# Row sums of the first query tile: new split of head pairs between TensorE and VectorE, and the SBUF placement of the sum buffers and Q staging slots

A Trainium2 kernel in raw Bass for eight cores, reviewed for correctness before it was run.

## The reference

~~~python
import numpy as np
import jax
import jax.numpy as jnp
def _softmax(x, axis=-1):
    return jax.nn.softmax(x, axis=axis)
def _gelu(x):
    return jax.nn.gelu(x, approximate=True)
def _silu(x):
    return jax.nn.silu(x)
def _sigmoid(x):
    return jax.nn.sigmoid(x)
def _layernorm(x, axis=-1, eps=1e-5):
    m = jnp.mean(x, axis=axis, keepdims=True)
    v = jnp.var(x, axis=axis, keepdims=True)
    return (x - m) / jnp.sqrt(v + eps)
def _scatter_add(tgt, idx, src, axis=0):
    return tgt.at[idx].add(src)
def _segment_sum(src, seg, n):
    return jax.ops.segment_sum(src, seg, n)
kernel_name = 'mk_sandwich_d1_jaxref_1024_84814b'
def setup_inputs(seed: int = 0):
    np.random.seed(seed)
    _w = jnp.asarray
    def _L0_attn_setup():
        import jax, jax.numpy as jnp
        import numpy as np
        HIDDEN = 1024
        HEADS = 16
        HEAD_DIM = HIDDEN // HEADS
        SCALE = HEAD_DIM ** (-0.5)
        EPS = 1e-06
        key = jax.random.key(seed)
        k1, k2, k3, k4, k5 = jax.random.split(key, 5)
        B, S = (2, 2048)
        std = HIDDEN ** (-0.5)
        return {'x': jax.random.normal(k1, (B, S, HIDDEN), dtype=jnp.float32), 'Wq': jax.random.normal(k2, (HIDDEN, HIDDEN), dtype=jnp.float32) * std, 'Wk': jax.random.normal(k3, (HIDDEN, HIDDEN), dtype=jnp.float32) * std, 'Wv': jax.random.normal(k4, (HIDDEN, HIDDEN), dtype=jnp.float32) * std, 'Wo': jax.random.normal(k5, (HIDDEN, HIDDEN), dtype=jnp.float32) * std}
    _L0_attn_in = _L0_attn_setup()
    def _L0_ffn_setup():
        import jax, jax.numpy as jnp
        import numpy as np
        D_IN, D_HID = (1024, 4096)
        def _ternary(key, shape):
            return jax.random.randint(key, shape, -1, 2).astype(jnp.float32)
        def _tlin(x, w, s):
            return jnp.einsum('bsi,oi->bso', x, w) * s
        key = jax.random.key(seed)
        ks = jax.random.split(key, 12)
        inv = lambda fan: 1.0 / np.sqrt(fan).astype(np.float32)
        return {'x': jax.random.normal(ks[0], (4, 2048, D_IN), dtype=jnp.float32), 'w1_w': _ternary(ks[1], (D_HID, D_IN)), 'w1_s': jax.random.uniform(ks[2], (D_HID,), dtype=jnp.float32) * inv(D_IN), 'w2_w': _ternary(ks[3], (D_HID, D_IN)), 'w2_s': jax.random.uniform(ks[4], (D_HID,), dtype=jnp.float32) * inv(D_IN), 'h1_w': _ternary(ks[5], (D_HID, D_HID)), 'h1_s': jax.random.uniform(ks[6], (D_HID,), dtype=jnp.float32) * inv(D_HID), 'h2_w': _ternary(ks[7], (D_HID, D_HID)), 'h2_s': jax.random.uniform(ks[8], (D_HID,), dtype=jnp.float32) * inv(D_HID), 'w3_w': _ternary(ks[9], (D_IN, D_HID)), 'w3_s': jax.random.uniform(ks[10], (D_IN,), dtype=jnp.float32) * inv(D_HID)}
    _L0_ffn_in = _L0_ffn_setup()
    _d = {
        "L0_attn_x": _L0_attn_in["x"],
        "L0_attn_Wq": _L0_attn_in["Wq"],
        "L0_attn_Wk": _L0_attn_in["Wk"],
        "L0_attn_Wv": _L0_attn_in["Wv"],
        "L0_attn_Wo": _L0_attn_in["Wo"],
        "L0_ffn_w1_w": _L0_ffn_in["w1_w"],
        "L0_ffn_w1_s": _L0_ffn_in["w1_s"],
        "L0_ffn_w2_w": _L0_ffn_in["w2_w"],
        "L0_ffn_w2_s": _L0_ffn_in["w2_s"],
        "L0_ffn_h1_w": _L0_ffn_in["h1_w"],
        "L0_ffn_h1_s": _L0_ffn_in["h1_s"],
        "L0_ffn_h2_w": _L0_ffn_in["h2_w"],
        "L0_ffn_h2_s": _L0_ffn_in["h2_s"],
        "L0_ffn_w3_w": _L0_ffn_in["w3_w"],
        "L0_ffn_w3_s": _L0_ffn_in["w3_s"],
    }
    _x0 = _d["L0_attn_x"]
    _d["L0_attn_x"] = jax.random.normal(jax.random.fold_in(jax.random.key(seed), 1), (2, 8192, 1024), dtype=_x0.dtype)
    del _x0
    return _d
def reference(L0_attn_x, L0_attn_Wq, L0_attn_Wk, L0_attn_Wv, L0_attn_Wo, L0_ffn_w1_w, L0_ffn_w1_s, L0_ffn_w2_w, L0_ffn_w2_s, L0_ffn_h1_w, L0_ffn_h1_s, L0_ffn_h2_w, L0_ffn_h2_s, L0_ffn_w3_w, L0_ffn_w3_s):
    def _L0_attn_ref(x, Wq, Wk, Wv, Wo):
        import jax, jax.numpy as jnp
        import numpy as np
        HIDDEN = 1024
        HEADS = 16
        HEAD_DIM = HIDDEN // HEADS
        SCALE = HEAD_DIM ** (-0.5)
        EPS = 1e-06
        B, S, H = x.shape
        def proj(W):
            y = jnp.einsum('bsh,oh->bso', x, W)
            return y.reshape(B, S, HEADS, HEAD_DIM).transpose(0, 2, 1, 3)
        q, k, v = (proj(Wq), proj(Wk), proj(Wv))
        scores = jnp.einsum('bhqd,bhkd->bhqk', q, k) * SCALE
        w = jax.nn.sigmoid(scores)
        w = w / (w.sum(axis=-1, keepdims=True) + EPS)
        out = jnp.einsum('bhqk,bhkd->bhqd', w, v)
        out = out.transpose(0, 2, 1, 3).reshape(B, S, H)
        return jnp.einsum('bsh,oh->bso', out, Wo)
    def _L0_ffn_ref(x, w1_w, w1_s, w2_w, w2_s, h1_w, h1_s, h2_w, h2_s, w3_w, w3_s):
        import jax, jax.numpy as jnp
        import numpy as np
        D_IN, D_HID = (1024, 4096)
        def _ternary(key, shape):
            return jax.random.randint(key, shape, -1, 2).astype(jnp.float32)
        def _tlin(x, w, s):
            return jnp.einsum('bsi,oi->bso', x, w) * s
        h = jax.nn.silu(_tlin(x, w1_w, w1_s)) * _tlin(x, w2_w, w2_s)
        h = jax.nn.gelu(_tlin(h, h1_w, h1_s), approximate=False)
        h = jax.nn.gelu(_tlin(h, h2_w, h2_s), approximate=False)
        return _tlin(h, w3_w, w3_s)
    x = L0_attn_x
    x = x + _layernorm(_L0_attn_ref(_layernorm(x, axis=-1), L0_attn_Wq, L0_attn_Wk, L0_attn_Wv, L0_attn_Wo), axis=-1)
    x = x + _layernorm(_L0_ffn_ref(_layernorm(x, axis=-1), L0_ffn_w1_w, L0_ffn_w1_s, L0_ffn_w2_w, L0_ffn_w2_s, L0_ffn_h1_w, L0_ffn_h1_s, L0_ffn_h2_w, L0_ffn_h2_s, L0_ffn_w3_w, L0_ffn_w3_s), axis=-1)
    return x
~~~

## The kernel before

This version passed the check below.

Parts that the change does not touch are left out, as marked.

~~~python
import numpy as np
from contextlib import ExitStack
import concourse.bass as bass
import concourse.mybir as mybir
from concourse.bass_utils import run_bass_kernel_spmd
F32 = mybir.dt.float32
BF16 = mybir.dt.bfloat16
AF = mybir.ActivationFunctionType
ALU = mybir.AluOpType
D, NH, DH, NCD, DHID, NCH = 1024, 16, 64, 8, 4096, 32
S_ALL, T_OWN = 8192, 2048
QT = 512
NQT = T_OWN // QT
BLK = 512
NBLK = S_ALL // BLK
NKC = S_ALL // 128
CK = 1024
NCK = S_ALL // CK
EPS_LN = 1e-5
EPS_ATT = 1e-6
ATT_SCALE = DH ** -0.5
INV_SQRT2 = 0.7071067811865476
WO0, W12_0, H1_0, H2_0, W3_0, NWB = 0, 2, 18, 50, 82, 90
ENGS = ("pe", "act", "dve", "sy", "gp")
class Item:
    def __init__(self, cost, fn, blk=None, last=False):
        self.w, self.fn, self.blk, self.last = cost, fn, blk, last
class Builder:
    def __init__(self):
        self.nc = bass.Bass("TRN2", target_bir_lowering=False)
        self.ctx = ExitStack()
        self.streams = {e: [] for e in ENGS}
        self.sems, self.cnt = {}, {}
        self.waited = {e: {} for e in ENGS}
    def sem(self, name):
        self.sems[name] = self.ctx.enter_context(self.nc.semaphore(name))
        self.cnt[name] = 0
        return name
    def emit(self, eng, fn, waits=(), inc=None, n=1):
        need = {}
        for s, v in waits:
            if v > self.waited[eng].get(s, 0):
                need[s] = max(v, need.get(s, 0))
        self.waited[eng].update(need)
        wl = [(self.sems[s], v) for s, v in need.items()]
        if inc is None:
            inc = eng
        self.cnt[inc] += n
        h = self.sems[inc]
        def closure(e, fn=fn, wl=wl, h=h, n=n):
            for hw, v in wl:
                e.wait_ge(hw, v)
            fn(e).then_inc(h, n)
        self.streams[eng].append(closure)
        return (inc, self.cnt[inc])
    def dma(self, eng, dst, src, sem, waits=()):
        return self.emit(eng, lambda e: e.dma_start(dst, src), waits, inc=sem, n=16)
    def act(self, out, in_, func, waits, **more):
        return self.emit("act", lambda e: e.activation(out, in_, func, **more), waits)
    def now(self, *engs):
        return [(s, self.cnt[s]) for s in engs if self.cnt[s] > 0]
    def put_off(self, ticks, fn):
        if ticks:
            self.steps.append((self.ticks + ticks, fn))
        else:
            fn()
    def tick(self):
        self.ticks += 1
        due = [fn for t, fn in self.steps if t <= self.ticks]
        self.steps = [(t, fn) for t, fn in self.steps if t > self.ticks]
        for fn in due:
            fn()
    def place(self, name, cols, dtype, off_kb, parts=128):
        off = int(off_kb * 1024)
        t = self.nc.alloc_sbuf_tensor_at(name, [parts, cols], dtype, offset=self.base + off)
        return t
    def tensors(self):
        nc = self.nc
        def din(n, s):
            return nc.dram_tensor(n, s, F32, kind="ExternalInput").ap()
        self.xT = din("xT", [NBLK, 128, NCD * BLK])
        self.xr = din("xr", [NKC, 128, D])
        self.wqkv = {n: din(n, [128, NCD * D]) for n in ("wq", "wk", "wv")}
        self.wb = din("wb", [NWB, 128, 4096])
        self.s1, self.s2 = din("s1", [128, NCH]), din("s2", [128, NCH])
        self.hs1, self.hs2 = din("hs1", [128, NCH]), din("hs2", [128, NCH])
        self.s3 = din("s3", [128, NCD])
        self.ident = din("ident", [128, 128])
        self.out = nc.dram_tensor("out", [NQT, NCD, 128, QT], F32, kind="ExternalOutput").ap()
        self.K_sc = nc.dram_tensor("K_sc", [NCD, 128, S_ALL], BF16).ap()
        self.V_sc = nc.dram_tensor("V_sc", [NCD, 128, S_ALL], BF16).ap()
        self.Q_sc = nc.dram_tensor("Q_sc", [NQT, NCD, 128, QT], BF16).ap()
        self.y1_sc = nc.dram_tensor("y1_sc", [NQT, NCD, 128, QT], F32).ap()
        self.slab = self.ctx.enter_context(nc.sbuf_tensor("slab", [128, 207 * 1024], mybir.dt.uint8))
        self.base = nc.sbuf_base - 207 * 1024
        P = self.place
        o = 0.0
        self.wtil = [P(f"wtil{i}", 2048, BF16, o + 4 * i) for i in range(3)]
        o += 12
        self.acc = [P(f"acc{i}", 1024, F32, o + 4 * i) for i in range(2)]
        o += 8
        self.rhi, self.rlo = P("rhi", 1024, BF16, o), P("rlo", 1024, BF16, o + 2)
        o += 4
        self.otmp, self.rec = P("otmp", 512, F32, o), P("rec", 512, F32, o + 2)
        o += 4
        self.obuf = P("obuf", NCD * QT, BF16, o)
        o += 8
        self.qring = [P(f"qring{i}", QT, BF16, o + i) for i in range(2)]
        o += 2
        small = o
        def sm(name, cols, dtype=F32):
            nonlocal small
            t = P(name, cols, dtype, small)
            small += -(-cols * (4 if dtype == F32 else 2) // 32) * 32 / 1024
            return t
        self.onesb = sm("onesb", 128, BF16)
        self.onesf = sm("onesf", 128)
        self.idt = sm("idt", 128)
        self.rk, self.rv = sm("rk", NKC), sm("rv", NKC)
        self.s1b, self.s2b = sm("s1b", NCH), sm("s2b", NCH)
        self.hs1b, self.hs2b = sm("hs1b", NCH), sm("hs2b", NCH)
        self.he1, self.he2 = sm("he1", NCH), sm("he2", NCH)
        self.hh1, self.hh2 = sm("hh1", NCH), sm("hh2", NCH)
        self.s3b = sm("s3b", 8)
        self.epsl = sm("epsl", 8)
        self.mva = sm("mva", 2 * NKC)
        self.bns = [sm(f"bns{i}", 12) for i in range(2)]
        self.dg = [sm(f"dg{i}", 128) for i in range(2)]
        o = 43.0
        assert small <= o, small
        b = o
        self.wf = {}
        self.wbf = {n: P(n + "b", NCD * D, BF16, b + 16 * i) for i, n in enumerate(("wq", "wk", "wv"))}
        self.xTb = [P(f"xTb{i}", NCD * BLK, BF16, b + 48 + 8 * i) for i in range(2)]
        self.xrb = [P(f"xrb{i}", D, F32, b + 64 + 4 * i) for i in range(2)]
        self.kblk = [P(f"kblk{i}", NCD * BLK, BF16, b + 72 + 8 * i) for i in range(2)]
        self.vblk = [P(f"vblk{i}", NCD * BLK, BF16, b + 88 + 8 * i) for i in range(2)]
        self.oacc = P("oacc", NCD * QT, F32, b + 104)
        self.rsacc = P("rsacc", NCD // 2 * 1024, F32, b + 120)
        self.rs64 = P("rs64", NCD // 2 * QT, F32, b + 136)
        self.q0 = P("q0", NCD * QT, BF16, b + 152)
        self.qst = [P("qst0", QT, BF16, b + 160), P("qst1", QT, BF16, b + 163)]
        self.Rb = [P("Rb0", QT, F32, b + 161), P("Rb1", QT, F32, 24)]
        self.stgB = P("stgB", NCD * D, F32, b + 88)
        self.stgA = P("stgA", NCD * D, F32, b + 120)
        self.io = [P(f"io{i}", QT, F32, b + 2 * i) for i in range(4)]
        self.y1b = P("y1b", NCD * QT, BF16, b + 8)
        self.ln2 = P("ln2", NCD * QT, BF16, b + 8)
        self.wring = [P(f"wring{i}", 4096, BF16, b + 16 + 8 * i) for i in range(3)]
        self.tmp = [P(f"tmp{i}", QT, F32, b + 40 + 2 * i) for i in range(4)]
        self.asq = P("asq", NCD * 2 * QT, BF16, b + 48)
        self.y1 = P("y1", NCD * QT, F32, b + 48)
        self.kring = [P(f"kring{i}", CK, BF16, b + 64 + 2 * i) for i in range(4)]
        self.fb1 = P("fb1", NCH * QT, BF16, b + 72)
        self.fb2 = P("fb2", NCH * QT, BF16, b + 104)
        self.f = P("f", NCD * QT, BF16, b + 104)
        self.fsq = P("fsq", NCD * QT, BF16, b + 112)
        self.tmp += [P(f"tmp{i}", QT, F32, b + 136 + 2 * (i - 4)) for i in (4, 5)]
        self.y1sq = [P(f"y1sq{i}", QT, BF16, b + (140 + i if i < 4 else 156 + i)) for i in range(NCD)]
        self.vring = [P(f"vring{i}", CK, BF16, b + 144 + 2 * i) for i in range(4)]
        self.lnm = [P(f"lnm{i}", QT, F32, b + 152 + 2 * i) for i in range(2)]
        self.lnr = [P(f"lnr{i}", QT, F32, b + 156 + 2 * i) for i in range(2)]
        self.rsx = P("rsx", QT, F32, b + 154)
        self.xs = [P(f"xs{i}", QT, F32, b + (64 if i < 4 else 136) + 2 * i) for i in range(NCD)]
        self.qst8 = [P(f"qst8_{i}", QT, BF16, 12 + i) for i in range(8)]
        ps = lambda n, c: self.ctx.enter_context(nc.psum_tensor(n, [128, c], F32))
        self.psS = ps("psS", 2048)
        self.psO = ps("psO", 512)
        self.psF = [ps(f"psF{i}", 512) for i in range(3)]
    def semaphores(self):
        names = ["pe", "act", "dve", "gp", "ld_c", "ld_wf0", "ld_wf1", "ld_wf2", "ld_wf3", "ld_wv0", "ld_wv1", "ld_wv2",
                 "ld_wv3", "ld_wq0", "ld_wq1", "ld_wq2", "ld_wq3",
                 "ld_x0", "ld_x1", "ld_r0", "ld_r1", "ld_w0", "ld_w1", "ld_w2",
                 "ld_k0", "ld_k1", "ld_k2", "ld_k3", "ld_v0", "ld_v1", "ld_v2", "ld_v3", "ld_q0", "ld_q1",
                 "ld_i0", "ld_i1", "ld_i2", "ld_i3", "st_k0", "st_k1", "st_v0", "st_v1", "st_q0", "st_q1", "st_q2", "st_q3", "st_q4", "st_q5", "st_q6", "st_q7", "st_y",
                 "st_o0", "st_o1", "st_o2", "st_o3"]
        for s in names:
            self.sem(s)
    def bank(self):
        i = self.fq.pop(0)
        return i, self.f_free[i]
    def give(self, i, waits):
        self.f_free[i] = list(waits)
        self.fq.append(i)
    def tslot(self):
        i = self.tn % 6
        self.tn += 1
        return i, self.t_free[i]
    def start(self):
        E = self.emit
        self.fq, self.f_free = [0, 1, 2], [[], [], []]
        E("gp", lambda e: e.memset(self.onesb[:], 1.0))
        E("gp", lambda e: e.memset(self.onesf[:], 1.0))
        self.ones_ok = [E("gp", lambda e: e.memset(self.epsl[:], EPS_LN))]
        self.xfree = [[], []]
        self.load_x(0)
        toks = {}
        quarter = [slice(i * 2 * D, (i + 1) * 2 * D) for i in range(4)]
        toks["wk"] = [self.dma("sy", self.stgA[:, sl], self.wqkv["wk"][:, sl], f"ld_wf{i}")
                      for i, sl in enumerate(quarter)]
        self.rfree = [[], []]
        self.xr_tok = {}
        for t in range(2):
            self.load_r(t)
        toks["wv"] = [self.dma("sy", self.stgB[:, sl], self.wqkv["wv"][:, sl], f"ld_wv{i}")
                      for i, sl in enumerate(quarter)]
        for src, dst in ((self.s1, self.s1b), (self.s2, self.s2b), (self.hs1, self.hs1b),
                         (self.hs2, self.hs2b), (self.ident, self.idt)):
            self.dma("sy", dst[:], src, "ld_c")
        self.c_ok = [self.dma("sy", self.s3b[:], self.s3, "ld_c")]
        self.w_ok["wk"] = self.fold(self.stgA, self.wbf["wk"], toks["wk"], 0)
        for t in range(2):
            self.stats_tile(t)
        toks["wq"] = [self.dma("sy", self.stgA[:, sl], self.wqkv["wq"][:, sl], f"ld_wq{i}", self.w_ok["wk"])
                      for i, sl in enumerate(quarter)]
        self.load_x(1, toks["wv"][-1:])
        items = self.proj_items(0)
        for it in items[:6]:
            it.fn()
        for t in range(2, 4):
            self.stats_tile(t)
        self.w_ok["wv"] = self.fold(self.stgB, self.wbf["wv"], toks["wv"], 1)
        self.stats_rows(0, 4)
        for it in items[6:8]:
            it.fn()
        self.vfree = [list(self.w_ok["wv"]), list(self.w_ok["wv"])]
        for i, it in enumerate(items[8:16]):
            it.fn()
            if i == 1:
                for r in items[16:19]:
                    r.fn()
            if i == 3:
                self.w_ok["wq"] = self.fold(self.stgA, self.wbf["wq"], toks["wq"], 0)
        for i, it in enumerate(items[19:]):
            it.fn()
            if i % 2:
# ... lines 237 to 259 left out
    def load_x(self, b, waits=()):
        p = b % 2
        src = self.xT[b if b < NBLK else b - NBLK + 2]
        self.xtok[b] = self.dma("gp", self.xTb[p][:], src, f"ld_x{p}", self.xfree[p] + list(waits))
    def load_r(self, t):
        p = t % 2
        self.xr_tok[t] = self.dma("sy", self.xrb[p][:], self.xr[t], f"ld_r{p}", self.rfree[p])
    def stats_tile(self, t):
        p = t % 2
        E = self.emit
# ... lines 270 to 284 left out
    def proj_items(self, pos):
        E = self.emit
        p = pos % 2
        b = pos if pos < NBLK else pos - NBLK + 2
        items = []
        x = self.xTb[p]
        def k_item(oc):
            bk, fw = self.bank()
            def mm(e):
# ... lines 294 to 296 left out
                return i
            t = E("pe", mm, [self.xtok[pos], self.w_ok["wk"][oc // 2]] + fw)
            kb = self.kblk[p][:, oc * BLK:(oc + 1) * BLK]
            if pos == 0:
                d = self.act(kb, self.psF[bk][:], AF.Copy, [t])
            else:
# ... lines 303 to 307 left out
                src = bass.AP(self.kblk[p], 0, [[NCD * BLK, 128], [BLK, NCD], [1, BLK]])
                self.k_st[b] = self.dma("sy", dst, src, f"st_k{p}", [d])
        def v_item(tk, oh):
            bk, fw = self.bank()
            tg = b * 4 + tk
            def mm(e):
                for ic in range(NCD):
                    i = e.matmul(self.psF[bk][:], x[:, ic * BLK + tk * 128: ic * BLK + tk * 128 + 128],
                                 self.wbf["wv"][:, ic * D + oh * 512: ic * D + oh * 512 + 512],
                                 start=(ic == 0), stop=(ic == NCD - 1))
                return i
            t = E("pe", mm, [self.xtok[pos], self.w_ok["wv"][2 * oh + 1]] + fw)
            dst = bass.AP(self.vblk[p], (oh * 4) * BLK + tk * 128, [[NCD * BLK, 128], [BLK, 4], [1, 128]])
            src = bass.AP(self.psF[bk], 0, [[512, 128], [128, 4], [1, 128]])
            a = self.act(dst, src, AF.Copy, [t] + self.vfree[p] + self.r_ok[tg], scale=self.rv[:, tg:tg + 1])
            self.give(bk, [a])
            if (tk, oh) == (3, 1):
                self.v_ok[b] = [a]
                dst = bass.AP(self.V_sc.tensor, b * BLK, [[S_ALL, 128], [128 * S_ALL, NCD], [1, BLK]])
                src = bass.AP(self.vblk[p], 0, [[NCD * BLK, 128], [BLK, NCD], [1, BLK]])
                self.v_st[b] = self.dma("sy", dst, src, f"st_v{p}", [a])
                if b >= 2:
                    self.x_done(pos)
        Rb = self.Rb[pos % 2]
        rst = {}
        def r_diag(j):
            tg = b * 4 + j
            i = j % 2
            rst[j] = E("dve", lambda e: e.tensor_scalar_mul(self.dg[i][:], self.idt[:], self.rv[:, tg:tg + 1]),
                       self.c_ok + self.r_ok[tg] + self.dg_free[i])
        def r_mm(j, fw):
            i, bk = j % 2, rst["bk"]
            t = E("pe", lambda e: e.matmul(self.psF[bk][:, j * 128:(j + 1) * 128], self.onesf[:], self.dg[i][:],
                                           start=True, stop=True), [rst[j]] + self.ones_ok + fw)
            self.dg_free[i] = [t]
            return t
        def r_a():
            r_diag(0)
            r_diag(1)
        def r_b():
            rst["bk"], fw = self.bank()
            r_mm(0, fw)
            r_mm(1, fw)
            r_diag(2)
            r_diag(3)
        def r_c():
            r_mm(2, [])
            t = r_mm(3, [])
            a = self.act(Rb[:], self.psF[rst["bk"]][:], AF.Copy, [t] + self.rb_free[pos % 2])
            self.give(rst["bk"], [a])
            self.rb_ok[pos % 2] = [a]
        def q_item(oc):
            bk, fw = self.bank()
            def mm(e):
                for ic in range(NCD):
                    i = e.matmul(self.psF[bk][:], self.wbf["wq"][:, ic * D + oc * 128: ic * D + oc * 128 + 128],
                                 x[:, ic * BLK:(ic + 1) * BLK], start=(ic == 0), stop=(ic == NCD - 1))
                return i
            t = E("pe", mm, [self.xtok[pos], self.w_ok["wq"][oc // 2]] + fw)
            if b == 0:
                d = E("dve", lambda e: e.tensor_mul(self.q0[:, oc * QT:(oc + 1) * QT], self.psF[bk][:], Rb[:]),
                      [t] + self.rb_ok[pos % 2])
                self.q0_ok = [d]
            else:
                i = oc % 2 if pos < NBLK else oc
                dst = (self.qst if pos < NBLK else self.qst8)[i]
                d = E("dve", lambda e: e.tensor_mul(dst[:], self.psF[bk][:], Rb[:]),
                      [t] + self.rb_ok[pos % 2] + self.qst_free[i])
                self.qst_free[i] = [self.dma("sy", self.Q_sc[b, oc], dst[:], f"st_q{i}", [d])]
            self.give(bk, [d])
            self.rb_free[pos % 2] = [d]
            if oc == NCD - 1:
                self.q_done = [t]
                self.x_done(pos)
        if pos < NBLK:
            for oc in range(NCD):
                items.append(Item(8, lambda oc=oc: k_item(oc)))
            for tk in range(4):
                for oh in range(2):
                    items.append(Item(8, lambda tk=tk, oh=oh: v_item(tk, oh)))
        if pos < 2 or pos >= NBLK:
            items += [Item(0, r_a), Item(0, r_b), Item(0, r_c)]
            for oc in range(NCD):
                items.append(Item(8, lambda oc=oc: q_item(oc)))
        return items
    def x_done(self, b):
        self.xfree[b % 2] = self.now("pe")
        if b + 2 < NBLK + 2:
            self.load_x(b + 2)
    def att_batch(self, kt, koff, k_w, vt, voff, v_w, q_ap, q_w, kcg, first, last, add, done, evac=None,
                  rs=None):
        E = self.emit
        rs = rs or (first, last)
        w = self.wn % 3
        self.wn += 1
        sig = []
        for j in range(2):
            def mm(e, j=j):
                for h in range(2):
                    i = e.matmul(self.psS[:, j * 1024 + h * 512: j * 1024 + h * 512 + 512],
                                 kt[h * 64:h * 64 + 64, koff + j * 128: koff + j * 128 + 128],
                                 q_ap[h * 64:h * 64 + 64], start=True, stop=True)
                return i
            t = E("pe", mm, k_w + q_w + self.s_free[j])
            a = self.act(self.wtil[w][:, j * 1024:(j + 1) * 1024], self.psS[:, j * 1024:(j + 1) * 1024], AF.Sigmoid,
                         [t] + self.w_free[w] + self.r_ok[kcg + j], scale=self.rk[:, kcg + j:kcg + j + 1])
            self.s_free[j] = [a]
            sig.append(a)
        s_tok = t
        prev, self.pend = self.pend, None
        if prev is not None:
            prev()
        def pv():
            def mm(e):
                for j in range(2):
                    for h in range(2):
                        i = e.matmul(self.psO[h * 64:h * 64 + 64, :],
                                     vt[:, voff + j * 128 + h * 64: voff + j * 128 + h * 64 + 64],
                                     self.wtil[w][:, j * 1024 + h * 512: j * 1024 + h * 512 + 512],
                                     start=(first and j == 0), stop=(last and j == 1))
                    if add is None:
                        for h in range(2):
                            i = e.matmul(self.psF[bk][h * 64:h * 64 + 64, :], self.onesb[:, 0:64],
                                         self.wtil[w][:, j * 1024 + h * 512: j * 1024 + h * 512 + 512],
                                         start=(rs[0] and j == 0), stop=(rs[1] and j == 1))
                return i
            fw = []
            if add is None:
                if rs[0]:
# ... lines 437 to 439 left out
            if evac is not None:
                evac(t)
            d = None
            if add is not None:
                d = add(self.wtil[w], sig)
            self.w_free[w] = [t] + ([d] if d else [])
            done(t, d)
        self.pend = pv
        return s_tok
    def att_close(self):
        prev, self.pend = self.pend, None
        if prev is not None:
            prev()
    def adds(self, dst, fresh):
        def add(wt, sig):
            E = self.emit
            if fresh:
                return E("dve", lambda e: e.tensor_tensor(dst, wt[:, 0:1024], wt[:, 1024:2048], ALU.add),
                         [sig[1]] + self.acc_w)
            d = E("dve", lambda e: e.tensor_tensor(dst, dst, wt[:, 0:1024], ALU.add), [sig[0]] + self.now("dve"))
            return E("dve", lambda e: e.tensor_tensor(dst, dst, wt[:, 1024:2048], ALU.add), [sig[1], d])
        return add
    def normalise(self, hp, sums, s_w, o_src, o_w, more=None):
        E = self.emit
        st = {}
        def high():
            st["a"] = self.act(self.rhi[:], sums, AF.Copy, s_w + self.rh_free)
        def low():
            st["d"] = E("dve", lambda e: e.tensor_tensor(self.rlo[:], sums, self.rhi[:], ALU.subtract),
                        [st["a"]] + self.rh_free)
            self.acc_w = [st["a"], st["d"]]
        def total():
            bk, fw = self.bank()
            def mm(e):
                for h in range(2):
                    for s, r in enumerate((self.rhi, self.rlo)):
                        i = e.matmul(self.psF[bk][h * 64:h * 64 + 64, :], self.onesb[:, 0:64],
                                     r[:, h * 512:h * 512 + 512], start=(s == 0), stop=(s == 1))
                return i
            t = E("pe", mm, [st["a"], st["d"]] + fw)
            self.rh_free = [t]
            if more is None:
                r = E("dve", lambda e: e.tensor_scalar_add(self.rec[:], self.psF[bk][:], EPS_ATT),
                      [t] + self.rec_free)
            else:
                r = E("dve", lambda e: e.scalar_tensor_tensor(self.rec[:], self.psF[bk][:], EPS_ATT, more,
                                                              ALU.add, ALU.add), [t] + self.rec_free)
            self.give(bk, [r])
            st["r"] = r
        def divide():
            r = E("dve", lambda e: e.reciprocal(self.rec[:], self.rec[:]), [st["r"]])
            r = E("dve", lambda e: e.tensor_mul(self.obuf[:, hp * QT:(hp + 1) * QT], o_src, self.rec[:]),
                  [r] + o_w + self.ob_free)
            self.rec_free = [r]
            self.otmp_free = [r]
            self.ob_ok = [r]
            self.n_norm += 1
        for k, fn in enumerate((high, low, total, divide)):
            self.put_off(k + 1, fn)
    def att0_block(self, b):
        E = self.emit
        p = b % 2
        end = b == NBLK - 1
        for hp in range(NCD):
            on_pe = hp % 2 == 1
            dst = (self.rs64[:, hp // 2 * QT:(hp // 2 + 1) * QT] if on_pe else
                   self.rsacc[:, hp // 2 * 1024:(hp // 2 + 1) * 1024])
            o = self.oacc[:, hp * QT:(hp + 1) * QT]
            def plus(s, ps, t):
                if b == 0:
                    return E("dve", lambda e: e.tensor_copy(s, ps[:]), [t] + self.acc_w)
                return E("dve", lambda e: e.tensor_tensor(s, s, ps[:], ALU.add), [t])
            def evac(t, hp=hp, dst=dst, on_pe=on_pe, o=o, plus=plus):
                if end:
                    finish(t, hp, dst, on_pe, o, plus)
                    return
                self.o_free = [plus(o, self.psO, t)]
                if on_pe:
                    self.give(self.rs_bank, [plus(dst, self.psF[self.rs_bank], t)])
                if hp == NCD - 1:
                    self.vfree[p] = [t, self.v_st[b]]
            def done(t, d, hp=hp):
                if d is not None:
                    self.rs_tok[hp] = [d]
            def finish(t, hp, dst, on_pe, o, plus):
                bk = self.rs_bank
                if not on_pe:
                    def mm(e):
                        for h in range(2):
                            for s, r in enumerate((self.rhi, self.rlo)):
                                i = e.matmul(self.psF[bk][h * 64:h * 64 + 64, :], self.onesb[:, 0:64],
                                             r[:, h * 512:h * 512 + 512], start=False, stop=(s == 1))
                        return i
                    t2 = E("pe", mm, self.hl_ok)
                    self.rh_free = [t2]
                d = plus(o, self.psO, t)
                self.o_free = [d]
                if on_pe:
                    r = E("dve", lambda e: e.scalar_tensor_tensor(self.rec[:], self.psF[bk][:], EPS_ATT, dst,
                                                                  ALU.add, ALU.add), [t] + self.rec_free)
                else:
                    r = E("dve", lambda e: e.tensor_scalar_add(self.rec[:], self.psF[bk][:], EPS_ATT),
                          [t2] + self.rec_free)
                self.give(bk, [r])
                r = E("dve", lambda e: e.reciprocal(self.rec[:], self.rec[:]), [r])
                r = E("dve", lambda e: e.tensor_mul(self.obuf[:, hp * QT:(hp + 1) * QT], o, self.rec[:]), [r, d])
                self.rec_free = [r]
                self.ob_ok = [r]
                self.n_norm += 1
            for g in range(2):
                if end and g == 0 and not on_pe:
                    a = self.act(self.rhi[:], dst, AF.Copy, self.rs_tok[hp] + self.rh_free)
                    d = E("dve", lambda e, dst=dst: e.tensor_tensor(self.rlo[:], dst, self.rhi[:], ALU.subtract),
                          [a] + self.rh_free)
                    self.hl_ok = [a, d]
                kc = b * 4 + g * 2
                add = None if on_pe or end else self.adds(dst, b == 0 and g == 0)
                t = self.att_batch(self.kblk[p], hp * BLK + g * 256, self.k_ok[b], self.vblk[p], hp * BLK + g * 256,
                                   self.v_ok[b], self.q0[:, hp * QT:(hp + 1) * QT], self.q0_ok, kc,
                                   g == 0, g == 1, add, done, evac if g == 1 else None,
                                   (g == 0, g == 1 and on_pe) if end else None)
                self.kfree[p] = [t, self.k_st[b]]
                yield
    def chunk_order(self):
        for q in range(1, NQT):
            for hp in range(NCD):
                for ck in range(NCK):
                    yield q, hp, ck
    def load_kv(self, kind):
        n = self.kvn[kind]
        if n >= len(self.chunks):
            return
        self.kvn[kind] += 1
        q, hp, ck = self.chunks[n]
        s = n % 4
        ring, src, free = ((self.kring, self.K_sc, self.kr_free) if kind == "k" else
# ... lines 576 to 578 left out
        w = free[s] + [st[b1], st[b1 - 1]]
        self.kv_tok[kind, n] = self.dma("sy", ring[s][:], src[hp, :, ck * CK:(ck + 1) * CK], f"ld_{kind}{s}", w)
    def load_q(self, n):
        if n >= (NQT - 1) * NCD:
            return
        q, hp = 1 + n // NCD, n % NCD
        self.q_tok[n] = self.dma("sy", self.qring[n % 2][:], self.Q_sc[q, hp], f"ld_q{n % 2}",
                                 self.qr_free[n % 2] + sum(self.qst_free, []))
    def att_rest(self, n_pe):
        n = 0
        for c, (q, hp, ck) in enumerate(self.chunks):
            qn = (q - 1) * NCD + hp
            s = c % 4
            acc = self.acc[qn % 2]
            for g in range(4):
                kc = ck * 8 + g * 2
                first, last = kc == 0, kc == NKC - 2
                on_pe, n = n < n_pe, n + 1
                def done(t, d, c=c, s=s, g=g, last=last, hp=hp, acc=acc, qn=qn, close=(n == n_pe)):
                    if close:
                        a = self.act(self.rsx[:], self.psF[self.rs_bank][:], AF.Copy, [t])
# ... lines 600 to 604 left out
                    if last:
                        a = self.act(self.otmp[:], self.psO[:], AF.Copy, [t] + self.otmp_free)
                        self.o_free = [a]
                        if qn == 0:
                            self.normalise(hp, acc[:], [d] + self.rsx_ok, self.otmp[:], [a], self.rsx[:])
                        else:
                            self.normalise(hp, acc[:], [d], self.otmp[:], [a])
                t = self.att_batch(self.kring[s], g * 256, [self.kv_tok["k", c]], self.vring[s], g * 256,
                                   [self.kv_tok["v", c]], self.qring[qn % 2][:], [self.q_tok[qn]], kc,
                                   first, last, None if on_pe else self.adds(acc[:], first or n == n_pe + 1), done,
                                   None, (first, n == n_pe))
                if g == 3:
# ... lines 617 to 637 left out
    def ln_items(self, a_of, sq_of, ready, k, lag, load):
        E = self.emit
# ... lines 640 to 674 left out
    def chain_items(self, q):
        E = self.emit
        items = []
        A = lambda c: self.asq[:, c * 1024: c * 1024 + 512]
        SQ = lambda c: self.asq[:, c * 1024 + 512: c * 1024 + 1024]
# ... lines 680 to 743 left out
        def all_y():
            while len(self.y_ok) < NCD:
                self.tick()
            return self.y_ok[NCD - 1]
# ... lines 748 to 766 left out
    def w12_items(self, q):
        E = self.emit
# ... lines 769 to 800 left out
    def h_items(self, q, which):
        E = self.emit
# ... lines 803 to 806 left out
        def item(oc, part):
# ... lines 808 to 834 left out
            def scaled():
# ... lines 836 to 840 left out
                (self.fb2_tok if which == 1 else self.fb1_tok)[oc] = [a]
            for k, fn in enumerate((erf, product, scaled)):
                self.put_off(k + 1, fn)
        for oc in range(NCH):
# ... lines 845 to 847 left out
    def w3_items(self, q):
        E = self.emit
# ... lines 850 to 881 left out
    def final_items(self, q):
        E = self.emit
        F = lambda c: self.f[:, c * QT:(c + 1) * QT]
# ... lines 885 to 911 left out
    def merge(self, items, att, n):
        alike = not any(i.w for i in items)
        total = len(items) if alike else sum(i.w for i in items)
        done = made = 0
        for it in items:
# ... lines 917 to 922 left out
    def build(self):
# ... lines 924 to 944 left out
        todo = []
        for b in range(1, NBLK):
            items = self.proj_items(b)
            if b in spans:
# ... lines 949 to 952 left out
            if todo:
# ... lines 954 to 957 left out
                out = []
                for i, it in enumerate(items):
                    out.append(it)
                    lo, hi = i * len(st) // len(items), (i + 1) * len(st) // len(items)
                    out += st[lo:hi]
                items = out
            if b == NBLK - 1:
                kept = [self.proj_items(NBLK), self.proj_items(NBLK + 1)]
                for i, its in enumerate(kept):
                    for j in range(3):
                        items.insert(3 + 6 * i + 2 * j, its[j])
# ... lines 969 to 1001 left out
        order = []
        for it in chain[0] + sum(spans, []):
            if it.blk is not None and it.blk not in order:
                order.append(it.blk)
        self.w_order = order
        for _ in range(3):
            self.load_w()
        self.merge(kept[0][3:] + kept[1][3:], self.att0_block(NBLK - 1), 16)
        n_pe = 22
        att = self.att_rest(n_pe)
        for _ in range(2):
            next(att)
        p0 = self.now("pe", "act", "dve") + [self.k_st[NBLK - 1], self.k_st[NBLK - 2],
                                             self.v_st[NBLK - 1], self.v_st[NBLK - 2]] + sum(self.qst_free, [])
        self.asq_free = list(p0)
        self.t_free = [list(p0) for _ in range(6)]
# ... lines 1018 to 1026 left out
        per = NKC // 2 * NCD
        for i, part in enumerate(spans):
            self.merge(part, att, per - n_pe if i == 0 else per if i < 3 else 0)
            if i < 3:
# ... lines 1031 to 1035 left out
    def mix(self, main, side, lead):
        out = list(main[:lead])
        n, k = len(main) - lead, 0
        for i, it in enumerate(main[lead:]):
            out.append(it)
            while k < len(side) * (i + 1) // n:
                out.append(side[k])
                k += 1
# ... lines 1044 to 1099 left out
def lay_inputs(inputs):
# ... lines 1101 to 1103 left out
    for c in range(8):
        b, q = c // 4, c % 4
        xc = np.roll(x[b], -q * T_OWN, axis=0)
        m = {"xT": np.ascontiguousarray(xc.reshape(NBLK, BLK, NCD, 128).transpose(0, 3, 2, 1)).reshape(
                 NBLK, 128, NCD * BLK),
             "xr": np.ascontiguousarray(xc).reshape(NKC, 128, D)}
        m.update(w)
# ... lines 1111 to 1123 left out
~~~

## The change

The change moves one more head pair's row sums in `att0_block` from TensorE to VectorE. The pairs in `PE_SUMS = (1, 4, 6)` use the ones-matmul, and the other five accumulate in `rsacc`. To make room, `rsacc` grows to 20 KB and `rs64` becomes three separate 2 KB tensors, one of them in the idle upper half of `acc[1]`. The late Q staging ring `qst8` shrinks from eight slots to six so that it stays clear of that tensor.

~~~diff
--- before.py
+++ after.py
@@ -18,8 +18,9 @@
 NCK = S_ALL // CK
 EPS_LN = 1e-5
 EPS_ATT = 1e-6
 ATT_SCALE = DH ** -0.5
+PE_SUMS = (1, 4, 6)
 INV_SQRT2 = 0.7071067811865476
 WO0, W12_0, H1_0, H2_0, W3_0, NWB = 0, 2, 18, 50, 82, 90
 ENGS = ("pe", "act", "dve", "sy", "gp")
 class Item:
@@ -135,10 +136,10 @@
         self.xrb = [P(f"xrb{i}", D, F32, b + 64 + 4 * i) for i in range(2)]
         self.kblk = [P(f"kblk{i}", NCD * BLK, BF16, b + 72 + 8 * i) for i in range(2)]
         self.vblk = [P(f"vblk{i}", NCD * BLK, BF16, b + 88 + 8 * i) for i in range(2)]
         self.oacc = P("oacc", NCD * QT, F32, b + 104)
-        self.rsacc = P("rsacc", NCD // 2 * 1024, F32, b + 120)
-        self.rs64 = P("rs64", NCD // 2 * QT, F32, b + 136)
+        self.rsacc = P("rsacc", (NCD - len(PE_SUMS)) * 1024, F32, b + 120)
+        self.rs64 = [P(f"rs64_{i}", QT, F32, o) for i, o in enumerate((b + 140, b + 142, 18))]
         self.q0 = P("q0", NCD * QT, BF16, b + 152)
         self.qst = [P("qst0", QT, BF16, b + 160), P("qst1", QT, BF16, b + 163)]
         self.Rb = [P("Rb0", QT, F32, b + 161), P("Rb1", QT, F32, 24)]
         self.stgB = P("stgB", NCD * D, F32, b + 88)
@@ -161,9 +162,9 @@
         self.lnm = [P(f"lnm{i}", QT, F32, b + 152 + 2 * i) for i in range(2)]
         self.lnr = [P(f"lnr{i}", QT, F32, b + 156 + 2 * i) for i in range(2)]
         self.rsx = P("rsx", QT, F32, b + 154)
         self.xs = [P(f"xs{i}", QT, F32, b + (64 if i < 4 else 136) + 2 * i) for i in range(NCD)]
-        self.qst8 = [P(f"qst8_{i}", QT, BF16, 12 + i) for i in range(8)]
+        self.qst8 = [P(f"qst8_{i}", QT, BF16, 12 + i) for i in range(6)]
         ps = lambda n, c: self.ctx.enter_context(nc.psum_tensor(n, [128, c], F32))
         self.psS = ps("psS", 2048)
         self.psO = ps("psO", 512)
         self.psF = [ps(f"psF{i}", 512) for i in range(3)]
@@ -368,9 +369,9 @@
                 d = E("dve", lambda e: e.tensor_mul(self.q0[:, oc * QT:(oc + 1) * QT], self.psF[bk][:], Rb[:]),
                       [t] + self.rb_ok[pos % 2])
                 self.q0_ok = [d]
             else:
-                i = oc % 2 if pos < NBLK else oc
+                i = oc % 2 if pos < NBLK else oc % 6
                 dst = (self.qst if pos < NBLK else self.qst8)[i]
                 d = E("dve", lambda e: e.tensor_mul(dst[:], self.psF[bk][:], Rb[:]),
                       [t] + self.rb_ok[pos % 2] + self.qst_free[i])
                 self.qst_free[i] = [self.dma("sy", self.Q_sc[b, oc], dst[:], f"st_q{i}", [d])]
@@ -500,11 +501,11 @@
         E = self.emit
         p = b % 2
         end = b == NBLK - 1
         for hp in range(NCD):
-            on_pe = hp % 2 == 1
-            dst = (self.rs64[:, hp // 2 * QT:(hp // 2 + 1) * QT] if on_pe else
-                   self.rsacc[:, hp // 2 * 1024:(hp // 2 + 1) * 1024])
+            on_pe = hp in PE_SUMS
+            n = hp - sum(p < hp for p in PE_SUMS)
+            dst = self.rs64[PE_SUMS.index(hp)][:] if on_pe else self.rsacc[:, n * 1024:(n + 1) * 1024]
             o = self.oacc[:, hp * QT:(hp + 1) * QT]
             def plus(s, ps, t):
                 if b == 0:
                     return E("dve", lambda e: e.tensor_copy(s, ps[:]), [t] + self.acc_w)
~~~

## The check

The check is the build for the chip, then a run in the instruction-level simulator with its race detector on. The run must end, and the outputs must be finite and agree with the reference within bounds. The ways it can end:

A. it passes
B. a data race: two accesses to the same memory (SBUF, PSUM or DRAM) that nothing orders, a PSUM bank conflict among them
C. a semaphore race: a wait that different increments can meet, or an increment or clear that is not ordered with a wait and can change what the wait sees
D. deadlock or hang: instructions wait on each other for ever, whether the build finds the cycle, the simulator stops, or the run times out
E. NaN or inf turns up in an output or on the way
F. wrong values: finite, but they differ from the reference by more than the check allows
G. a read of memory that was never written or still holds another tile's data, or an access out of bounds
H. the build refuses the kernel: no space, an operand or instruction that the hardware rules do not allow, or a check of the builder such as low-precision accumulation
I. the chip stops the program with an error

## The review, before the run

**SBUF map (safe).** `rsacc` is 5 × 4 KB at b+120..140. `rs64_0` and `rs64_1` fill b+140..144, so the b+120..144 footprint is unchanged. `rs64_2` is at 18..20 KB, the upper half of `acc[1]`. `qst8` now ends at 18 KB. In the code shown, `acc[1]` is first written at `qn == 1`, long after head pair 6 has finished.

**Indices (safe).** `n = hp - sum(p < hp for p in PE_SUMS)` maps 0, 2, 3, 5, 7 to 0..4. The generator's `p` does not overwrite `p = b % 2`. At `b == 0`, both kinds of sum buffer are written before they are read.

**Q staging (safe).** With `oc % 6`, oc 6 and 7 reuse slots 0 and 1. The DVE write waits on `self.qst_free[i]`, the full count of the slot's last store. Two stores on one `st_q` semaphore are therefore never in flight together. `sum(self.qst_free, [])` still covers the last store of each slot.

**PSUM banks and deadlock (safe).** One row-sum bank is held at a time, as before. Every wait names a token that was already emitted, so no cycle can form.

**Reuse of b+136..144 (safe).** `tmp4` and `tmp5` now overlay pair 7's sums. `t_free = p0` is taken after two `next(att)` calls, and the first of these emits pair 7's finish.

**`rhi`/`rlo` in the last block: least trust.** There is one `rhi` and one `rlo`. For a VectorE pair in the end block, `if end and g == 0 and not on_pe:` fills both before the call to `att_batch`. The consumer is the matmul in `finish`. It runs from the pending `pv` of g == 1, which is emitted inside the next pair's g == 0 batch.

The old rule `hp % 2 == 1` always put a TensorE pair between two users, so `finish` ran before the next fill. Now pairs 2 and 3 are both VectorE pairs. The emission order is:

1. hp 2, g 0: ACT writes `rhi` (a2), DVE reads it to write `rlo` (d2), and `hl_ok = [a2, d2]`. The batch then emits `pv` of hp 1.
2. hp 2, g 1: scores and sigmoids, then `pv` of (2, 0).
3. hp 3, g 0: ACT writes `rhi` (a3), DVE writes `rlo` (d3), and `hl_ok = [a3, d3]`.
4. Only then is `pv` of (2, 1) emitted, with `finish` for hp 2. It waits on a3 and d3 and adds pair 3's sums.

a3 waits on `self.rs_tok[3] + self.rh_free`. `rs_tok[3]` is a DVE add from block 14, and `rh_free` is still the finish matmul of hp 0. Neither covers d2, the DVE read of `rhi` for hp 2.

The indirect paths do not cover d2 either:
- The ACT sigmoids between d2 and a3 wait on score matmuls and on `w_free`, which is the `pv` three batches back.
- The Q projection between the two batches of hp 2 takes a bank freed by the Q projection in hp 1's gap, before d2.
- The first PE instruction that waits past d2 is `pv` of (2, 0), through `o_free`. It comes after the last score matmul that ACT waits for.

So the ACT write a3 and the DVE read d2 touch `rhi` with nothing to order them. The Trainium skill's architecture page says engines run in parallel and synchronise only through semaphores.

**Numerics.** Pair 2 of tile 0 is divided by its own block-15 sum plus pair 3's sums over blocks 0..14. Scores are near unit variance, so each row sum is about 4096 ± 19. The two pairs differ by about 0.65 %. Pair 2 feeds an eighth of the `Wo` input, so the attention branch moves by about 0.2 %, near bf16 noise. The result is wrong, but a tolerance check may not see it.

Pairs 5 and 7 each follow a TensorE pair, and their fills wait on the finish of pairs 3 and 5, so they are ordered.

Chances: A 12, B 66, C 2, D 2, E 1, F 13, G 2, H 1, I 1.

Forecast: B

## The result

The version failed with a data race.

~~~text
RaceCondition: Single-core race (core 0)
WRITE(rhi_48) without proper synchronization with prior op READ(rhi_48) which is DVE instruction #840, but this WRITE is only synchronized with DVE instructions through #838.
Prior Instruction I-35414 : DVE TensorTensor out=[dt.bfloat16@rlo_49_set:[[1024, 128], [1, 1024]]] in=[dt.float32@rsacc_87_set+1024:[[5120, 128], [1, 1024]], dt.bfloat16@rhi_48_set:[[1024, 128], [1, 1024]]] op=AluOpType.subtract  update:S[dve]++1
Current Instruction I-28296 : ACT Activation out=[dt.bfloat16@rhi_48_set:[[1024, 128], [1, 1024]]] in=[dt.float32@rsacc_87_set+2048:[[5120, 128], [1, 1024]], 0, 1, 0] func=ActivationFunctionType.Copy  update:S[act]++1
~~~

## The repair

A later version passed the same check. Against the failing version:

~~~diff
--- before.py
+++ after.py
@@ -542,19 +542,19 @@
                     r = E("dve", lambda e: e.tensor_scalar_add(self.rec[:], self.psF[bk][:], EPS_ATT),
                           [t2] + self.rec_free)
                 self.give(bk, [r])
                 r = E("dve", lambda e: e.reciprocal(self.rec[:], self.rec[:]), [r])
                 r = E("dve", lambda e: e.tensor_mul(self.obuf[:, hp * QT:(hp + 1) * QT], o, self.rec[:]), [r, d])
                 self.rec_free = [r]
                 self.ob_ok = [r]
                 self.n_norm += 1
             for g in range(2):
-                if end and g == 0 and not on_pe:
+                if end and g == 1 and not on_pe:
                     a = self.act(self.rhi[:], dst, AF.Copy, self.rs_tok[hp] + self.rh_free)
                     d = E("dve", lambda e, dst=dst: e.tensor_tensor(self.rlo[:], dst, self.rhi[:], ALU.subtract),
                           [a] + self.rh_free)
                     self.hl_ok = [a, d]
                 kc = b * 4 + g * 2
                 add = None if on_pe or end else self.adds(dst, b == 0 and g == 0)
                 t = self.att_batch(self.kblk[p], hp * BLK + g * 256, self.k_ok[b], self.vblk[p], hp * BLK + g * 256,
                                    self.v_ok[b], self.q0[:, hp * QT:(hp + 1) * QT], self.q0_ok, kc,
                                    g == 0, g == 1, add, done, evac if g == 1 else None,
~~~

## Why

**Where it fails.** In the last block of `att0_block` every head pair whose sums are kept by VectorE passes through one `rhi` and one `rlo`. The fill is guarded by `if end and g == 0 and not on_pe:`. The consumer is the matmul in `finish`, which `evac` calls for g == 1. `att_batch` stores that work as `self.pend = pv` and emits it inside the following batch, after that batch's scores and sigmoids. That batch is g == 0 of the next pair. A pair's fill is therefore emitted two batches before its consumer, and if the next pair is also a VectorE pair, its g == 0 fill precedes that consumer.

**Why it used to hold.** With `on_pe = hp % 2 == 1` a TensorE pair stood between any two fills. The consumer of pair 0 was emitted in the first batch of pair 1, before pair 2's fill. It left `self.rh_free = [t2]` for that fill to wait on.

**What the change did.** `PE_SUMS = (1, 4, 6)` puts 0, 2, 3, 5 and 7 on VectorE, so pairs 2 and 3 are adjacent. Only this pair of neighbours breaks the rule; 5 and 7 each follow a TensorE pair.

**How the message arises.** The row of `rsacc` is 5 × 1024 = 5120 elements. The slots for 0, 2, 3, 5, 7 are n = 0 to 4. The prior read has `rsacc_87_set+1024`, so n = 1, which is pair 2's subtraction. The current write has `rsacc_87_set+2048`, so n = 2, which is pair 3's `Copy` into `rhi`. That `Copy` waits on `self.rs_tok[hp] + self.rh_free`. The first token is a DVE add from block 14. The second is still pair 0's finish matmul. Neither covers DVE #840, and what ACT had learned by other waits reached only #838.

**A second effect of the same lines.** `finish` reads `self.hl_ok` when it is emitted. For pair 2 that is after pair 3's fill, so it waits for pair 3's tokens and multiplies pair 3's sums. Pair 2 would be normalised with the wrong stored sums whatever the timing. The `rlo` that the raced subtraction produces is overwritten by pair 3's subtraction before any matmul reads it. This follows from the code; it was not run, since the checker stopped at the race.

**The repair.** Its one changed line makes the guard `g == 1`. The order becomes:

1. Pair 2's fill, then batch (2, 1).
2. Batch (3, 0), which emits pair 2's `finish`. It waits on pair 2's own `hl_ok` and sets `rh_free` to its matmul.
3. Pair 3's fill, which waits on that matmul, before batch (3, 1).

The matmul waited for pair 2's subtraction, so the `rhi` write now follows the read through `rh_free`. The same move gives pair 2 its own sums. It is a cure, not a silenced check. `rs_tok` is still valid at g == 1, because `add` is `None` in the end block and `done` then leaves it alone. The placement of `rs64`, the larger `rsacc` and the six `qst8` slots stay as the change made them and played no part.

**Not settled.** The runs do not show which instruction #838 is, since `merge` is left out in part. They also do not show whether the wrong sums alone would have exceeded the bounds.

## On a chip

Yes, by the code: `finish` for pair 2 waits for pair 3's fill and uses its sums, so that pair would be normalised wrongly on a chip as well, whatever the timing. The raced read itself is unprotected there too, because the Trainium skill's architecture overview says engines run in parallel and synchronise only through semaphores, but its product is overwritten before use. No chip run is shown, and the size of the error is only estimated.

## The review in hindsight

The review was right, and named the same two instructions that the tool reports. The deciding step was to list emission order across batch boundaries instead of trusting the tokens: "Only then is `pv` of (2, 1) emitted, with `finish` for hp 2." From there it evaluated what `rh_free` actually held at pair 3's fill: "`rh_free` is still the finish matmul of hp 0."

It also went on to rule out indirect ordering through sigmoids and score matmuls, which a direct reading of the wait list would have left open.

One closing step is weaker than it sounds. "The Q projection between the two batches of hp 2 takes a bank freed by the Q projection in hp 1's gap, before d2" depends on how `merge` interleaves items, and the body of its loop is left out. The tool message agrees with the conclusion, since ACT was synchronised only through #838. It does not confirm that particular path.

The review described the race and the wrong sums separately but did not say that the raced `rlo` is discarded, so that the lasting harm comes from the wrong sums alone.

## What to carry to other kernels

When a change alters which loop trips use a single staging buffer, look for a rule that the old pattern kept by accident, such as two users never being neighbours. List emission order for the new neighbours, counting work that is deferred to the next trip. Then evaluate the free token at the moment the second writer is emitted. A token that the deferred consumer has not yet updated covers earlier users at most, not the data that consumer still needs, and a consumer that looks up its tokens late may also pick up the next user's data.
